# A change to a kernel

A Trainium2 kernel in raw Bass. Each change is traced through the code before it is run; then its result is given, and at the end why.

## The inputs

From the reference program:

~~~python
kernel_name = 'mk_seq_postln_d1_jaxref_r8_4fed11'
~~~

The reference program's inputs, by name, type and shape:

~~~text
L0_attn_x: float32 [4, 512, 256]
L0_attn_W_in: float32 [256, 512]
L0_attn_conv_w: float32 [256, 256, 4]
L0_attn_conv_b: float32 [256]
L0_attn_W_x: float32 [256, 160]
L0_attn_W_dt: float32 [128, 256]
L0_attn_b_dt: float32 [256]
L0_attn_A_log: float32 [256, 16]
L0_attn_D: float32 [256]
L0_attn_W_out: float32 [256, 256]
L0_ffn_w_router: float32 [256]
L0_ffn_wq: float32 [256, 2048]
L0_ffn_bq: float32 [2048]
L0_ffn_wk: float32 [256, 1024]
L0_ffn_bk: float32 [1024]
L0_ffn_wv: float32 [256, 1024]
L0_ffn_bv: float32 [1024]
L0_ffn_wo: float32 [2048, 256]
L0_ffn_w_gate: float32 [256, 1024]
L0_ffn_w_up: float32 [256, 1024]
L0_ffn_w_down: float32 [1024, 256]
L0_ffn_ln1_w: float32 [256]
L0_ffn_ln2_w: float32 [256]
~~~

## The kernel

This version passes the check below. Parts that the changes do not touch are left out, as marked.

~~~python
from contextlib import ExitStack
import numpy as np
import concourse.bass as bass
from concourse import mybir
F32 = mybir.dt.float32
BF16 = mybir.dt.bfloat16
ALU = mybir.AluOpType
ACT = mybir.ActivationFunctionType
AX = mybir.AxisListType
P = 128
HEAD_DIM = 128
N_HEADS = 16
N_KV = 8
CAPACITY = 0.125
ROPE_THETA = 10000.0
LN_EPS = 1e-5
RMS_EPS = 1e-6
# ... lines 18 to 24 stand in the diff
    -24: ("xT0", "xT1"), -23: ("cv0a",), -22: ("cv0b",), -21: ("cv0c",), -20: ("cv0d",), -19: ("cv1a",),
    -18: ("cv1b",), -17: ("cv1c",), -16: ("cv1d",), -13: ("su", "r0", "r1"), -12: ("dt",), -11: ("bc",),
    -10: ("rs", "cr", "dl0", "dl1"), -9: ("s1",), -8: ("s2",), -7: ("s3",), -6: ("s4",), -5: ("s5", "s6"),
    -3: ("du0", "du1"),
}
FIRST_FRONT = ("xT0", "xT1", "cv0a", "cv0b", "cv0c", "cv0d", "cv1a", "cv1b", "cv1c", "cv1d", "su", "dt", "bc",
               "cr", "dl0", "dl1", "rs", "s1", "r0", "r1", "s3")
EARLY = ("xT0", "xT1", "cv0a", "cv0b", "cv0c", "cv0d", "cv1a")
FIRST_BU = ("cv0c", "cv0d")
TAIL_AT = {
    2: ("y0", "y1", "g0", "g1"), 4: ("o0",), 5: ("o1",), 6: ("ls0", "ls1"), 7: ("lp0", "lp1"),
    8: ("la0", "la1"), 9: ("lx0", "lx1", "ld0", "ld1"), 10: ("sb",), 11: ("k0",), 12: ("k1",), 13: ("k2", "k3"),
# ... lines 37 to 59 left out
def block_kernel(nc, x, W_in, conv_w, conv_b, W_x, W_dt, b_dt, A_log, D, W_out, w_router, wq, bq, wk, bk, wv, bv,
                 wo, w_gate, w_up, w_down, ln1_w, ln2_w, inv_freq, out):
    B, L, DM = x.shape
    DIN, NST = A_log.shape
# ... lines 64 to 66 left out
    C = L // P
    KD = DM // P
    K = max(1, int(L * CAPACITY))
    S = B * K
    ST = S // P
    PAD = TAPS - 1
    NCOL = DM + 1
    HQK = N_HEADS + N_KV
# ... lines 75 to 98 left out
        add_rest(("cw", i))
    add_rest("wT")
# ... lines 101 to 107 stand in the diff
        b, n = t // NST, t % NST
        return [(b - 1, piece) for piece in TAIL_AT.get(n, ())] if b >= 1 else []
# ... lines 110 to 160 left out
    with ExitStack() as ctx:
        def sb(name, shape, dt=F32):
            return ctx.enter_context(nc.sbuf_tensor(name, shape, dt))
        def sem(name):
            return ctx.enter_context(nc.semaphore(name))
        bank = [ctx.enter_context(nc.psum_tensor(f"bank{i}", [P, 512], F32)) for i in range(8)]
# ... lines 167 to 176 left out
        def wait_filled(eng, name):
            i, k = fills.at[name]
            eng.wait_ge(filled[i], k + 1)
# ... lines 180 to 184 left out
        ident = sb("ident", [P, P])
        ident16 = sb("ident16", [P, P], BF16)
        ones = sb("ones", [P, P])
        before = sb("before", [P, P])
# ... lines 189 to 207 left out
        front_a, (conv_t, w_in_s, w_inT, spare) = parts("front_a", [(TAPS, KD, DIN), (KD, 2 * DIN), (KD, DM), (KD, DM)])
        conv_x = conv_raw[:].rearrange("p a b -> p (a b)").rearrange("p (t k o) -> p t k o", t=TAPS, k=KD)
        front_b, (pre, sp_e, delta, xsT) = parts("front_b", [(KD, L)] * 4)
# ... lines 211 to 213 left out
        w_out_s = sb("w_out_s", [P, KD, DM])
        NVEC = 5 * KD + N_HEADS + 2 * N_KV
        vec_rows = sb("vec_rows", [NVEC, P])
        vec = sb("vec", [P, NVEC])
# ... lines 218 to 225 stand in the diff
        sin_tab = sb("sin_tab", [P, C, HEAD_DIM])
        copies = [parts(f"copy{i}", [(KD, L)] * 3 + [(C, DM), (KD, L), (C, DM)]) for i in range(2)]
        silu_r, uT, resT, du_rows = ([copies[i][1][j] for i in range(2)] for j in range(4))
        duT, x_rows = copies[0][1][4:]
        dtT = sb("dtT", [P, L])
# ... lines 231 to 250 stand in the diff
        z = sb("z", [P, C, DM])
        compared = z[:].rearrange("p c d -> p (c d)").bitcast(BF16).rearrange("p (c j) -> p c j", c=C)
        stats = sb("stats", [P, C, 6])
# ... lines 254 to 260 stand in the diff
        ranks = sb("ranks", [P, 3, C])
# ... lines 262 to 264 left out
        onehot = sb("onehot", [P, B // 2, C, 2 * K])
# ... lines 266 to 284 left out
        NQK = 4
        qk_raw = state_buf[:, 0:2 * NQK * P].rearrange("p (a b s) -> p a b s", a=NQK, b=2)
        qk_swap = state_buf[:, 2 * NQK * P:4 * NQK * P].rearrange("p (a b s) -> p a b s", a=NQK, b=2)
        probs = y_buf[:, 0:9 * P].rearrange("p (a s) -> p a s", a=3)
        probsT = y_buf[:, 9 * P:15 * P].rearrange("p (a s) -> p a s", a=2)
        x_att = state_buf[:, 0:ST * DM].rearrange("p (t d) -> p t d", t=ST)
# ... lines 291 to 296 stand in the diff
        hT = h_buf[:, ST * DM:].rearrange("p (k s) -> p k s", k=KD)
        in_x = [sem(f"in_x{i}") for i in range(2)]
        in_w = {n: sem(f"in_{n}") for n in ("w_in", "conv0", "conv1", "vec", "w_x", "w_dt", "w_out", "a", "router", "freq",
# ... lines 300 to 302 left out
        a_ready = sem("a_ready")
# ... lines 304 to 318 left out
        delta_ready = sem("delta_ready")
        z_act = sem("z_act")
        z_dve = sem("z_dve")
        bu_filled = sem("bu_filled")
# ... lines 323 to 329 stand in the diff
        g_ready = sem("g_ready")
        var_ready = sem("var_ready")
        rstd_ready = sem("rstd_ready")
        rows_ready = sem("rows_ready")
        x1_ready = sem("x1_ready")
        diag_ready = sem("diag_ready")
        chosen_ready = sem("chosen_ready")
# ... lines 337 to 354 left out
        last_ready = sem("last_ready")
# ... lines 356 to 362 stand in the diff
            def load_x(b):
                if b >= 1:
                    wait_filled(sp, ("xT1", b - 1))
                sp.dma_start(x_rows, x[b].rearrange("(c p) d -> p c d", p=P)).then_inc(in_x[b % 2], 16)
            def load(name, dst, src):
                sp.dma_start(dst, src).then_inc(in_w[name], 16)
            for k in range(KD):
                load(f"conv{k}", conv_raw[:, k, :], conv_w[k * P:(k + 1) * P].rearrange("p i t -> p (i t)"))
            load("w_in", w_in_s, W_in.rearrange("(k p) n -> p k n", p=P))
            load_x(0)
            row = 0
            for v, n in ((conv_b, KD), (b_dt, KD), (D, KD), (ln1_w, KD), (ln2_w, KD), (bq, N_HEADS), (bk, N_KV), (bv, N_KV)):
                load("vec", vec_rows[row:row + n, :], v.rearrange("(r p) -> r p", p=P))
# ... lines 376 to 398 stand in the diff
                    sp.wait_ge(c_staged, 16 * (b + 1))
# ... lines 400 to 431 stand in the diff
            sp.wait_ge(scanned, NU)
# ... lines 433 to 438 stand in the diff
                    sp.dma_start(out[b].rearrange("(c p) d -> p c d", p=P), out_rows[:, b]).then_inc(stored, 16)
            for i in range(2):
                if i == 1:
                    sp.wait_ge(last_ready, 1)
                rows = out[B - 1, 2 * i * P:2 * (i + 1) * P].rearrange("(c p) d -> p c d", p=P)
                sp.dma_start(rows, out_rows[:, B - 1, 2 * i:2 * i + 2]).then_inc(stored, 16)
            sp.wait_ge(stored, 16 * (B + 1))
        @block.tensor
        def _(pe):
# ... lines 448 to 510 left out
            def tail(b, piece):
# ... lines 512 to 535 left out
                elif piece == "pf":
                    pe.wait_ge(chosen_ready, b + 1)
                    mm = pe.matmul(t[:, 0:C], before[:], chosen[:], start=True, stop=True)
                    for w in range(1, C):
                        mm = pe.matmul(t[:, w:C], ones[:], chosen[:, 0:C - w], start=False, stop=True,
                                       skip_group_check=True)
                elif piece == "ga":
# ... lines 543 to 549 stand in the diff
                    for i, tab in enumerate((cos_tab, sin_tab)):
                        for c in range(C):
                            mm = pe.matmul(t[:, i * P:(i + 1) * P], tab[:, c, :], onehot[:, b // 2, c, :],
# ... lines 553 to 578 stand in the diff
                wait_free(pe, name)
# ... lines 580 to 583 left out
            def make_qk(p, j):
                name = ("qk", p, j)
                wait_free(pe, name)
                if j == 0:
                    pe.wait_ge(scanned, NU)
                    pe.wait_ge(in_w["w_qk"], 32)
# ... lines 590 to 596 left out
            def make_v(v):
                p, half = v // 2, v % 2
# ... lines 599 to 606 left out
            for v in range(4):
                o, k0 = v // 2, 2 * (v % 2)
# ... lines 609 to 638 left out
            for piece in EARLY:
                front(1, piece)
                if piece == "cv0b":
                    front(0, "du0")
                    front(0, "du1")
                elif piece in FIRST_BU:
                    turn_bu(FIRST_BU.index(piece))
# ... lines 646 to 653 stand in the diff
                    turn_bu(2 * t + 3)
                for b, piece in fronts(t):
# ... lines 656 to 663 stand in the diff
                elif piece[0] == "v":
# ... lines 665 to 768 left out
        def _(act):
            seq = [0]
            def link(ins):
                seq[0] += 1
                ins.then_inc(act_seq, 1)
                act.wait_ge(act_seq, seq[0])
# ... lines 775 to 779 left out
            def front(b, piece):
# ... lines 781 to 817 left out
                elif piece == "bc":
                    if b >= 1:
                        wait_filled(act, ("cr", b - 1))
# ... lines 821 to 830 left out
                elif piece == "s1":
                    wait_drained(act, ("dl0", b))
                    if b == 0:
                        for h in range(KD):
                            wait_drained(act, (f"dl{h}", 0))
                            link(act.activation(delta[:, h, :], pre[:, h, :], ACT.Abs))
                            act.activation(sp_e[:, h, :], delta[:, h, :], ACT.Exp, scale=-1.0).then_inc(sp_exp, 1)
# ... lines 838 to 844 stand in the diff
                    if b == 0:
                        for h in range(KD):
                            act.wait_ge(sp_one, h + 1)
                            act.activation(delta[:, h, :], sp_w[:, h, :], ACT.Ln).then_inc(sp_log, 1)
# ... lines 849 to 851 left out
                    act.activation(delta, sp_w, ACT.Ln).then_inc(sp_log, KD)
            def rope_tables():
                half = HEAD_DIM // 2
                act.wait_ge(angles, 1)
                ang = z[:, 0:2, :].rearrange("p a b -> p (a b)").rearrange("p (c f) -> p c f", c=C)
                for tab, f0, sign in ((cos_tab, 0, 1.0), (sin_tab, half, -1.0)):
                    act.activation(tab[:, :, 0:half], ang[:, :, f0:f0 + half], ACT.Sin, scale=sign).then_inc(tables, 1)
                    act.activation(tab[:, :, half:], ang[:, :, f0:f0 + half], ACT.Sin).then_inc(tables, 1)
            def tail(b, piece):
                name = (piece, b)
                if piece in ("o0", "o1"):
                    o = int(piece[-1])
                    if b >= 1:
                        act.wait_ge(x1_ready, 2 * b)
                        act.wait_ge(chosen_ready, b)
                    copy_out(name, flat(z[:, 2 * o:2 * o + 2, :]))
# ... lines 868 to 876 stand in the diff
                    r = K * (b % 2)
                    wait_filled(act, name)
                    drain_done(name, act.activation(sel[r:r + K, b // 2, :], at(name)[r:r + K, 0:NCOL], ACT.Copy))
                elif piece == "cs" and b % 2 == 1:
                    wait_filled(act, name)
# ... lines 882 to 905 stand in the diff
                wait_filled(act, name)
                for k in range(KD):
                    last = act.activation(hT[:, k, p * P:(p + 1) * P], at(name)[:, k * P:(k + 1) * P], ACT.Copy,
                                          scale=vec[:, w + k:w + k + 1])
                drain_done(name, last)
            def exchange(p, j):
                name = ("qk", p, j)
# ... lines 913 to 919 stand in the diff
                for i in range(2):
                    w = BQ + 2 * j + i
                    src = at(name)[:, i * P:(i + 1) * P]
                    act.activation(qk_swap[0:mid, i0 % NQK, i, :], src[mid:, :], ACT.Identity, bias=vec[mid:, w:w + 1])
# ... lines 924 to 926 left out
            def copy_v(v):
                if v == 0:
                    wait_filled(act, ("du1", B - 1))
                copy_out(("v", v), v_rows[:, v // 2, (v % 2) * 512:(v % 2 + 1) * 512])
            for v in range(4):
                o, k = v // 2, 2 * (v % 2)
                for t in range(2):
                    name = ("cw", v)
                    wait_filled(act, name)
                    ins = act.activation(conv_t[:, k + t, :, o * P:(o + 1) * P],
                                         at(name)[:, t * KD * P:(t + 1) * KD * P].rearrange("p (i o) -> p i o", i=KD), ACT.Copy)
# ... lines 938 to 948 stand in the diff
                copy_out(("vc", v), conv_x[:, k:k + 2, j, :], at(("vc", v))[:].rearrange("p (t o) -> p t o", t=2))
            for piece in FIRST_FRONT:
                if piece == "s3":
# ... lines 952 to 954 left out
            front(0, "du0")
# ... lines 956 to 973 stand in the diff
                    front(b, piece)
# ... lines 975 to 990 left out
            scale = float(HEAD_DIM) ** -0.5
            for i in range(N_HEADS + LAG_MIX):
                if i < N_HEADS:
# ... lines 994 to 998 left out
                    act.activation(probs[:, h % 3, 0:P], at(("sc", h))[:, 0:P], ACT.Exp, bias=bias[:, h, 0:1],
                                   scale=scale, accum_out=sums[:, h, 0:1])
# ... lines 1001 to 1017 left out
            for b in range(B):
                act.wait_ge(shift_ready, b + 1)
                act.wait_ge(out_rstd, b + 1)
                for c in range(C if b < B - 1 else 2):
                    ins = act.activation(out_rows[:, b, c, :], total[:, b, c, :], ACT.Identity,
                                         scale=rstd[:, b, c:c + 1], bias=shift[:, b, c:c + 1])
                ins.then_inc(out_ready, 1)
        @block.vector
        def _(dve):
            seq = [0]
            def link(ins):
                seq[0] += 1
                ins.then_inc(dve_seq, 1)
                dve.wait_ge(dve_seq, seq[0])
            def scan(u):
                t, j = u // 2, u % 2
# ... lines 1034 to 1048 stand in the diff
                    for h in range(KD):
                        w, e, v = sp_w[:, h, :], sp_e[:, h, :], pre[:, h, :]
# ... lines 1051 to 1055 left out
                    for h in range(KD):
                        dve.wait_ge(sp_log, h + 1)
                        dve.tensor_tensor(delta[:, h, :], delta[:, h, :], sp_e[:, h, :], ALU.add).then_inc(delta_ready, 1)
                        dve.wait_ge(delta_ready, h + 1)
                        dve.sem_inc(sp_max, 1)
                        dve.wait_ge(u_ready, 1)
                        dve.tensor_tensor(duT[:, h, :], delta[:, h, :], uT[0][:, h, :], ALU.mult).then_inc(du_ready, 1)
# ... lines 1063 to 1066 left out
                elif piece == "s5" and b == 1:
                    dve.wait_ge(sp_max, KD * (b + 1))
                    dve.wait_ge(sp_rest, b)
                    dve.tensor_tensor(delta, delta, sp_e, ALU.add).then_inc(delta_ready, KD)
                elif piece == "s6" and b == 1:
                    dve.wait_ge(delta_ready, KD * (b + 1))
                    dve.wait_ge(u_ready, b + 1)
                    wait_filled(dve, ("du1", b - 1))
                    dve.tensor_tensor(duT, delta, uT[b % 2], ALU.mult).then_inc(du_ready, KD)
            def tail(b, piece):
# ... lines 1077 to 1083 stand in the diff
                                             in1=bank[Y_BANK[o]][:], op0=ALU.mult, op1=ALU.add).then_inc(y_taken, 1)
                elif piece in ("ls0", "ls1"):
                    wait_drained(dve, (f"o{o}", b))
                    layer_norm_stats(z[:, 2 * o:2 * o + 2, :], 2 * o, var_ready)
                elif piece in ("lx0", "lx1"):
                    dve.wait_ge(rows_ready, 2 * b + o + 1)
# ... lines 1090 to 1104 stand in the diff
                                          accum_out=ranks[:, 0, c:c + 1])
                    dve.tensor_scalar(compared[:, c, a:], at(name)[:, a:], score, 0.0, ALU.is_gt, ALU.add,
                                      accum_out=ranks[:, 1, c:c + 1])
                    ins = dve.scalar_tensor_tensor(out=junk[:, 1, a:a + P], in0=at(name)[:, a:a + P], scalar=score,
# ... lines 1109 to 1112 left out
                    drain_done(name, ins)
# ... lines 1114 to 1116 left out
                    dve.tensor_scalar(chosen[:], ranks[:, 2, :], float(K), None, ALU.is_lt).then_inc(chosen_ready, 1)
                    dve.wait_ge(chosen_ready, b + 1)
# ... lines 1119 to 1128 left out
            def layer_norm_stats(rows, first, signal, slot=0):
                chunks = range(first, first + rows.shape[1])
                for c in chunks:
                    ins = dve.bn_stats(stats[:, c, :], rows[:, c - first, :])
                link(ins)
                for c in chunks:
                    ins = dve.bn_aggr(mv[:, slot, c, :], stats[:, c, :])
                ins.then_inc(signal, 1)
            def norm_sum(p):
                for b in (2 * p, 2 * p + 1):
                    wait_drained(dve, ("ga", b))
                dve.tensor_tensor_reduce(h_rows[:, p, :], sel[:, p, 0:DM], sel[:, p, 0:DM], 1.0, 0.0, ALU.mult, ALU.add,
                                         ss[:, p:p + 1]).then_inc(sel_stat, 1)
            def norm_rows(p):
                dve.wait_ge(sel_stat, p + 1)
                dve.wait_ge(sel_rstd, p + 1)
                dve.tensor_scalar(h_rows[:, p, :], sel[:, p, 0:DM], rrms[:, p:p + 1], None, ALU.mult).then_inc(h_ready, 1)
            def rotate(p, j):
                name = ("qk", p, j)
                i0 = p * HQK // 2 + j
                if j == 0:
                    wait_drained(dve, ("cs", 2 * p + 1))
# ... lines 1151 to 1157 stand in the diff
                for i in range(2):
                    w = BQ + 2 * j + i
                    ins = dve.scalar_tensor_tensor(out=qk_raw[:, i0 % NQK, i, :], in0=at(name)[:, i * P:(i + 1) * P],
                                                   scalar=vec[:, w:w + 1], in1=cosT[:, tokens], op0=ALU.add, op1=ALU.mult)
                drain_done(name, ins)
                part = qk_swap[:, i0 % NQK]
                dve.tensor_tensor(part, part, sinT[:, tokens].unsqueeze(1).to_broadcast([P, 2, P]), ALU.mult)\
                   .then_inc(rope_parts, 1)
            half = HEAD_DIM // 2
            dve.wait_ge(consts, N_CONST)
            dve.wait_ge(in_w["freq"], 16)
            ang, turns = (z[:, 2 * i:2 * i + 2, :].rearrange("p a b -> p (a b)").rearrange("p (c f) -> p c f", c=C)
                          for i in range(2))
            for c in range(C):
                for f0 in (0, half):
                    ins = dve.tensor_scalar(ang[:, c, f0:f0 + half], freq[:], token_no[:, c:c + 1], None, ALU.mult)
# ... lines 1174 to 1206 left out
            scale = float(HEAD_DIM) ** -0.5
# ... lines 1208 to 1240 left out
            for p in range(ST):
                ins = dve.tensor_tensor(x_att[:, p, :], x_att[:, p, :], sel[:, p, 0:DM], ALU.subtract)
            link(ins)
            for p in range(ST):
                ins = dve.tensor_scalar(x_att[:, p, :], x_att[:, p, :], gate[:, p, 1:2], None, ALU.mult)
# ... lines 1246 to 1255 left out
            def make_change(p):
                wait_filled(dve, ("dn", p))
                drain_done(("dn", p), dve.scalar_tensor_tensor(
                    out=change[:, p, :], in0=at(("dn", p))[:, 0:DM], scalar=gate[:, p, 1:2], in1=x_att[:, p, :],
                    op0=ALU.mult, op1=ALU.add))
                wait_drained(dve, ("dn", p))
# ... lines 1262 to 1271 stand in the diff
                wait_drained(dve, ("put", i))
                layer_norm_stats(total[:, b, c:c + 2, :], c, out_var, b)
            def make_shift(b, chunks=slice(0, C)):
                dve.scalar_tensor_tensor(out=shift[:, b, chunks], in0=mv[:, b, chunks, 0], scalar=-1.0,
                                         in1=rstd[:, b, chunks], op0=ALU.mult, op1=ALU.mult).then_inc(shift_ready, 1)
# ... lines 1277 to 1304 left out
            for c in range(2, C):
                ins = dve.tensor_scalar(out_rows[:, B - 1, c, :], total[:, B - 1, c, :], mv[:, B - 1, c, 0:1],
                                        rstd[:, B - 1, c:c + 1], ALU.subtract, ALU.mult)
            ins.then_inc(last_ready, 1)
        @block.gpsimd
        def _(pool):
            seq = [0]
            def link(ins):
                seq[0] += 1
                ins.then_inc(pool_seq, 1)
                pool.wait_ge(pool_seq, seq[0])
            def const(ins):
                ins.then_inc(consts, 1)
# ... lines 1318 to 1321 left out
            link(pool.memset(causal[:], 0.0))
            const(pool.affine_select(causal[:], causal[:], [[-1, P]], ALU.is_ge, NEG, base=0, channel_multiplier=1))
            const(pool.affine_select(earlier[:], ones[:], [[-1, P]], ALU.is_gt, 0.0, base=0, channel_multiplier=1))
            const(pool.iota(slot_no[:], [[1, K]], base=0, channel_multiplier=0, allow_small_or_imprecise_dtypes=True))
# ... lines 1326 to 1333 stand in the diff
                if piece == "rs":
# ... lines 1335 to 1341 left out
                elif piece == "s2":
                    pool.wait_ge(sp_exp, KD * (b + 1))
                    pool.tensor_scalar(sp_w, sp_e, 1.0, 1.0, ALU.add, ALU.mult).then_inc(sp_one, KD)
# ... lines 1345 to 1349 left out
                elif piece == "s5" and b > 1:
                    pool.wait_ge(sp_rest, b)
                    pool.wait_ge(sp_max, KD * (b + 1))
                    pool.tensor_tensor(delta, delta, sp_e, ALU.add).then_inc(delta_ready, KD)
                    pool.wait_ge(delta_ready, KD * (b + 1))
                elif piece == "s6" and b > 1:
                    pool.wait_ge(u_ready, b + 1)
# ... lines 1357 to 1367 stand in the diff
                return pool.tensor_tensor(dst, dst, half_pow[:, 0:dst.shape[1]], ALU.pow)
            def rms(count, halves):
                pool.wait_ge(sel_stat, count)
                inv_sqrt(rrms[:, halves], ss[:, halves], RMS_EPS, 1.0 / DM).then_inc(sel_rstd, 1)
# ... lines 1372 to 1378 left out
            def tail(b, piece):
                if piece in ("g0", "g1"):
# ... lines 1381 to 1387 left out
                    pool.tensor_tensor(gT[:, :, tokens], gT[:, :, tokens], silu_r[b % 2][:, :, tokens], ALU.mult).then_inc(g_ready, 1)
                elif piece in ("lp0", "lp1"):
# ... lines 1390 to 1392 left out
                    if b >= 1:
                        pool.wait_ge(rows_ready, 2 * b)
# ... lines 1395 to 1399 left out
                elif piece in ("ld0", "ld1"):
                    o = int(piece[-1])
                    pool.wait_ge(x1_ready, 2 * b + o + 1)
# ... lines 1403 to 1409 stand in the diff
            for t in range(B * NST):
# ... lines 1411 to 1459 left out
~~~

## The check

Each version is built for the chip and then run in the instruction-level simulator with its race detector on. The run must end, and the outputs must be finite and agree with the reference within bounds. A version can fail by a data race, a semaphore race, a deadlock, NaN or inf, wrong values, a read of memory that it has not written, or a refusal by the build. The simulator fills memory that was never written with NaN and refuses most reads of bytes that still belong to an earlier tile. The race detector takes semaphore waits and drains, with what follows from them, as order. Queue order serves between TensorE's matmuls and transposes, except in the row-tile case below; on another engine it does not order a compute instruction's write after an earlier compute instruction's read, whatever the distance. It also counts as data races, when nothing orders them, two engines on one PSUM bank and 32-partition quadrant, reads included; two matmuls from different row tiles of one tiling mode into one bank and quadrant; and two Pool instructions in which different Q7 cores both read or both write the same 16 partitions, the cores being counted from each operand's start partition. A wait on an engine's compute instruction covers its earlier compute instructions. Most reads of SBUF or PSUM bytes last written under another tensor's name are refused, padding included.

## Change 1, to the kernel above

~~~diff
--- before.py
+++ after.py
@@ -18,7 +18,6 @@
 ROUND = 1.5 * 2.0**23
 TWO_PI = 2.0 * np.pi
 LAG_TURN, LAG_MIX = 2, 3
-LAG_ADD = 3
 LAG_OUT = (4, 9)
 NEG = -1.0e38
 FRONT_AT = {
@@ -101,7 +100,8 @@
     add_rest("vec")
     for i in range(4):
         add_rest(("vc", i))
-    NPAIR = NST // 2
+    NQ = NST // 4
+    QP = P // 4
     T_LAST = B * NST - 1
     NU = 2 * B * NST
     def tails(t):
@@ -218,8 +218,8 @@
         CB, BDT, DSK, LN1, LN2 = (i * KD for i in range(5))
         BQ = 5 * KD
         BV = BQ + HQK
-        a_exp = sb("a_exp", [P, 2 * KD, NST])
-        a_neg = sb("a_neg", [P, 2 * KD, NPAIR])
+        a_exp = sb("a_exp", [P, 4 * KD, NST])
+        a_neg = sb("a_neg", [P, 4 * KD, NQ])
         router = sb("router", [P, DM])
         freq = sb("freq", [P, HEAD_DIM // 2])
         cos_tab = sb("cos_tab", [P, C, HEAD_DIM])
@@ -231,20 +231,20 @@
         bcT = sb("bcT", [2 * NST, L])
         c_stage = nc.dram_tensor("c_stage", [B, NST, L], F32, kind="Internal").ap()
         b_rows = sb("b_rows", [P, 2, C, NST])
-        fold = sb("fold", [P, P // 2])
-        NDA, NBU, NH, NZ, NCW = 4, 4, 6, 2, 4
+        fold = sb("fold", [P, QP])
+        NDA, NBU, NH, NZ, NCW = 4, 4, 4, 2, 2
+        KB, NDW = 4 * KD, 12
         BU_BANK, Y_BANK = (0, 2, 3, 1), (4, 5)
-        loop_buf = sb("loop_buf", [P, NZ * 2 * C * DM + 2 * 2 * KD * L])
-        zed = loop_buf[:, 0:NZ * 2 * C * DM].rearrange("p (s c k n d) -> p s c k n d", s=NZ, c=C, k=2 * KD, n=2)
-        delta_wide = loop_buf[:, NZ * 2 * C * DM:].rearrange("p (s i l) -> p s i l", s=2, i=2 * KD)
+        Z_ALL = NZ * 4 * C * DM
+        loop_buf = sb("loop_buf", [P, Z_ALL + KB * L])
+        zed = loop_buf[:, 0:Z_ALL].rearrange("p (s c k n d) -> p s c k n d", s=NZ, c=C, k=KB, n=4)
+        delta_wide = [loop_buf[:, Z_ALL + i * L:Z_ALL + (i + 1) * L] for i in range(KB)]
+        delta_wide += [copies[1][0][:, 4 * KD * L + i * L:4 * KD * L + (i + 1) * L] for i in range(NDW - KB)]
         decay = front_a[:, 0:NDA * L].rearrange("p (s l) -> p s l", s=NDA)
         assert TAPS * KD * DIN == NDA * L
-        c_own = sb("c_own", [P, 2 * L])
-        c_wide = [w_inT.rearrange("p k d -> p (k d)"), spare.rearrange("p k d -> p (k d)"), c_own[:, 0:L], c_own[:, L:]]
+        c_wide = [w_inT.rearrange("p k d -> p (k d)"), spare.rearrange("p k d -> p (k d)")]
         state_buf = sb("state", [P, 4 * KD * L])
-        in_buf = state_buf[:].rearrange("p (s j l) -> p s j l", s=4, j=2)
-        in_copy = copies[1][0][:, 4 * KD * L:].rearrange("p (s j l) -> p s j l", s=2, j=2)
-        state = [in_buf[:, i] for i in range(4)] + [in_copy[:, i] for i in range(2)]
+        state = state_buf[:].rearrange("p (s j l) -> p s j l", s=NH, j=2)
         y_buf = state_buf[:, 4 * L:]
         gT_buf = sb("gT", [P, KD * L])
         gT = gT_buf[:].rearrange("p (k l) -> p k l", k=KD)
@@ -254,7 +254,8 @@
         mv = sb("mv", [P, B, C, 2])
         rstd = sb("rstd", [P, B, C])
         shift = sb("shift", [P, B, C])
-        x1 = sb("x1", [P, B * C, NCOL])
+        x1 = sb("x1", [P, C, NCOL])
+        x1_stage = nc.dram_tensor("x1_stage", [B, P, C, DM], F32, kind="Internal").ap()
         junk = sb("junk", [P, 2, L], BF16)
         h_buf = sb("h", [P, ST * DM + KD * S])
         score_diag = sb("score_diag", [P, C, P])
@@ -291,6 +292,7 @@
         gate_s = state_buf[:, ST * DM:ST * DM + 2 * S].rearrange("p (a s) -> p a s", a=2)
         total = loop_buf[:, FC * S:FC * S + B * C * DM].rearrange("p (b c d) -> p b c d", b=B, c=C)
         out_rows = total
+        x1_all = loop_buf[:, HQK * S:HQK * S + B * C * DM].rearrange("p (b c d) -> p b c d", b=B, c=C)
         selT = gT_buf[:].rearrange("p (t l) -> p t l", t=ST)
         change = score_diag[:].rearrange("p a b -> p (a b)").rearrange("p (t d) -> p t d", t=ST)
         h_rows = h_buf[:, 0:ST * DM].rearrange("p (t d) -> p t d", t=ST)
@@ -323,7 +325,9 @@
         weighed = sem("weighed")
         summed = sem("summed")
         y_taken = sem("y_taken")
-        in_delta = [sem(f"in_delta{i}") for i in range(2)]
+        in_delta = [sem(f"in_delta{i}") for i in range(KD)]
+        x1_stored = sem("x1_stored")
+        x1_loaded = sem("x1_loaded")
         c_staged = sem("c_staged")
         in_c = [sem(f"in_c{i}") for i in range(NCW)]
         decay_made = sem("decay_made")
@@ -356,7 +360,7 @@
         stored = sem("stored")
         N_CONST = 11
         def z_count(g, c):
-            return 2 * (c + 1) if g == 0 else C + 2 * C * (g - 1) + 2 * (c + 1)
+            return 4 * (c + 1) if g == 0 else 2 * C + 4 * C * (g - 1) + 4 * (c + 1)
         block = ctx.enter_context(nc.Block())
         @block.sync
         def _(sp):
@@ -376,23 +380,27 @@
                 row += n
             load("w_x", w_x_s[:], W_x.rearrange("(k p) n -> p k n", p=P))
             load("w_dt", w_dt_s[:], W_dt)
-            for i in range(2):
-                load("a", a_exp[i * P // 2:(i + 1) * P // 2, :, :], A_log.rearrange("(k p) n -> p k n", p=P // 2))
+            for i in range(4):
+                load("a", a_exp[i * QP:(i + 1) * QP, :, :], A_log.rearrange("(k p) n -> p k n", p=QP))
             load("freq", freq[:], inv_freq.rearrange("(o n) -> o n", o=1).partition_broadcast(P))
             load("w_out", w_out_s[:], W_out.rearrange("(k p) n -> p k n", p=P))
             load("router", router[:], w_router.rearrange("(o n) -> o n", o=1).partition_broadcast(P))
             load_x(1)
-            def widen_delta(b):
-                if b >= 2:
-                    sp.wait_ge(decay_made, 2 * NST * (b - 1))
-                for h in range(KD):
-                    sp.wait_ge(delta_ready, KD * b + h + 1)
-                    for j in range(2):
-                        for i in range(2):
-                            sp.dma_start(delta_wide[i * P // 2:(i + 1) * P // 2, b % 2, 2 * h + j, :],
-                                         delta[j * P // 2:(j + 1) * P // 2, h, :]).then_inc(in_delta[b % 2], 16)
+            def widen_delta(b, h):
+                sp.wait_ge(delta_ready, KD * b + h + 1)
+                for j in range(4):
+                    slot = KB * b + 4 * h + j
+                    if slot >= NDW:
+                        b0, k0 = (slot - NDW) // KB, (slot - NDW) % KB
+                        sp.wait_ge(decay_made, 2 * NST * b0 + KB * (NQ - 1) + k0 + 1)
+                    for i in range(4):
+                        sp.dma_start(delta_wide[slot % NDW][i * QP:(i + 1) * QP, :],
+                                     delta[j * QP:(j + 1) * QP, h, :]).then_inc(in_delta[h], 16)
+            def store_x1(b):
+                sp.wait_ge(rows_ready, 2 * (b + 1))
+                sp.dma_start(x1_stage[b], x1[:, :, 0:DM]).then_inc(x1_stored, 16)
             def widen_c(g):
-                b, m = g // NPAIR, g % NPAIR
+                b, m = g // NQ, g % NQ
                 if m == 0:
                     wait_drained(sp, ("bc", b))
                     sp.dma_start(c_stage[b], bcT[NST:, :]).then_inc(c_staged, 16)
@@ -400,32 +408,39 @@
                 if g == 0:
                     wait_filled(sp, ("vc", 3))
                 if g >= NCW:
-                    sp.wait_ge(weighed, 2 * (g - NCW + 1))
-                for i in range(2):
-                    sp.dma_start(c_wide[g % NCW][i * P // 2:(i + 1) * P // 2, :],
-                                 c_stage[b, 2 * m + i:2 * m + i + 1, :].partition_broadcast(P // 2)).then_inc(in_c[g % NCW], 16)
+                    sp.wait_ge(weighed, 4 * (g - NCW + 1))
+                for i in range(4):
+                    sp.dma_start(c_wide[g % NCW][i * QP:(i + 1) * QP, :],
+                                 c_stage[b, 4 * m + i:4 * m + i + 1, :].partition_broadcast(QP)).then_inc(in_c[g % NCW], 16)
             for g in range(NCW):
                 widen_c(g)
-            widen_delta(0)
+            widen_delta(0, 0)
+            widen_delta(0, 1)
             load_x(2)
-            for g in range(NCW, B * NPAIR - 3):
-                if g % NPAIR == 0:
-                    widen_delta(g // NPAIR)
-                if g == NPAIR:
-                    load_x(3)
+            for g in range(NCW, B * NQ - 2):
+                b, m = g // NQ, g % NQ
                 widen_c(g)
+                if m == 0:
+                    widen_delta(b, 1)
+                elif m == 2 and b >= 1:
+                    store_x1(b - 1)
+                elif m == 3:
+                    if b == 0:
+                        load_x(3)
+                    widen_delta(b + 1, 0)
+            store_x1(B - 2)
             wait_filled(sp, ("r1", B - 1))
             wait_filled(sp, ("du1", B - 1))
-            sp.wait_ge(in_delta[(B - 1) % 2], 16 * 8 * (B // 2))
+            for h in range(KD):
+                sp.wait_ge(in_delta[h], 16 * 16 * B)
             sp.wait_ge(sp_max, KD * B)
             sp.wait_ge(du_ready, KD * B)
             sp.wait_ge(res_ready, B)
             load("w_v", w_v, wv.rearrange("(k p) n -> p k n", p=P))
-            widen_c(B * NPAIR - 3)
             load("w_o", w_o, wo.rearrange("(h p) n -> p h n", p=P))
-            widen_c(B * NPAIR - 2)
+            widen_c(B * NQ - 2)
             load("w_dn", w_dn, w_down.rearrange("(f p) n -> p f n", p=P))
-            widen_c(B * NPAIR - 1)
+            widen_c(B * NQ - 1)
             wait_drained(sp, ("o1", B - 2))
             load("w_qk", w_qk[:, :, 0:N_HEADS * HEAD_DIM], wq.rearrange("(k p) n -> p k n", p=P))
             load("w_qk", w_qk[:, :, N_HEADS * HEAD_DIM:], wk.rearrange("(k p) n -> p k n", p=P))
@@ -433,6 +448,9 @@
             sp.wait_ge(weighed, B * NST)
             load("w_gu", w_gu[:, :, 0:FF], w_gate.rearrange("(k p) n -> p k n", p=P))
             load("w_gu", w_gu[:, :, FF:], w_up.rearrange("(k p) n -> p k n", p=P))
+            store_x1(B - 1)
+            sp.wait_ge(x1_stored, 16 * B)
+            sp.dma_start(x1_all, x1_stage.rearrange("b p c d -> p b c d")).then_inc(x1_loaded, 16)
             for b in range(B):
                 sp.wait_ge(out_ready, b + 1)
                 if b < B - 1:
@@ -543,7 +561,7 @@
                     pe.wait_ge(onehot_ready, C * (b + 1))
                     r = K * (b % 2)
                     for c in range(C):
-                        mm = pe.matmul(t[r:r + K, 0:NCOL], onehot[:, b // 2, c, r:r + K], x1[:, C * b + c, :],
+                        mm = pe.matmul(t[r:r + K, 0:NCOL], onehot[:, b // 2, c, r:r + K], x1[:, c, :],
                                        start=(c == 0), stop=(c == C - 1))
                 elif piece == "cs":
                     pe.wait_ge(tables, 4)
@@ -553,26 +571,27 @@
                                            start=(c == 0), stop=(c == C - 1))
                 fill_done(name, mm)
             def turn_bu(u):
-                g, k = u // 4, u % 4
+                g, k = u // KB, u % KB
                 if u >= NBU:
                     pe.wait_ge(scanned, u - NBU + 1)
                 for c in range(C):
                     if k == 0:
                         if g == 0 and c >= C // 2:
-                            pe.wait_ge(z_dve, 2 * (c - C // 2 + 1))
+                            pe.wait_ge(z_dve, 4 * (c - C // 2 + 1))
                         else:
                             pe.wait_ge(z_act, z_count(g, c))
                     mm = turn(bank[BU_BANK[u % NBU]][:, c * P:(c + 1) * P],
                               zed[:, g % NZ, c, k].rearrange("p n d -> p (n d)"))
                 mm.then_inc(bu_filled, 1)
-            def add_states(t):
-                b, m, h = t // NST, t % NST // 2, t % 2
+            def add_states(w):
+                b, m, h = 2 * w // NST, 2 * w % NST // 4, w % 2
                 if m == 0 and b >= 1:
                     pe.wait_ge(y_taken, KD * (b - 1) + h + 1)
-                pe.wait_ge(weighed, t + 1)
-                for j in range(2):
-                    mm = pe.matmul(bank[Y_BANK[h]][j * P // 2:(j + 1) * P // 2, :], fold[:], state[t % NH][:, j, :],
-                                   start=(m == 0), stop=(m == NPAIR - 1))
+                pe.wait_ge(weighed, 2 * w + 2)
+                for j in range(4):
+                    mm = pe.matmul(bank[Y_BANK[h]][j * QP:(j + 1) * QP, :], fold[:],
+                                   state[:, (2 * w + j // 2) % NH, j % 2, :], start=(m == 0), stop=(m == NQ - 1),
+                                   tile_position=(0, j * QP))
                 mm.then_inc(summed, 1)
             def rows_to_T(name, count):
                 p = name[1]
@@ -646,8 +665,8 @@
             for t in range(B * NST):
                 if 2 * t + 2 < NU:
                     turn_bu(2 * t + 2)
-                if t >= LAG_ADD:
-                    add_states(t - LAG_ADD)
+                if t % 2 and t >= 3:
+                    add_states((t - 3) // 2)
                 for b, piece in tails(t):
                     tail(b, piece)
                 if 2 * t + 3 < NU:
@@ -656,8 +675,7 @@
                     front(b, piece)
                 if norms(t) == "ht":
                     rows_to_T(("h1T", 0), 1)
-            for t in range(T_LAST - LAG_ADD + 1, T_LAST + 1):
-                add_states(t)
+            add_states(T_LAST // 2)
             for piece in LAST_TAIL:
                 if piece[0] == "q":
                     make_qk(0, int(piece[1:]))
@@ -838,7 +856,8 @@
                         return
                     wait_drained(act, ("dl1", b))
                     act.wait_ge(du_ready, KD * b)
-                    act.wait_ge(in_delta[(b - 1) % 2], 16 * 8 * ((b + 1) // 2))
+                    for h in range(KD):
+                        act.wait_ge(in_delta[h], 16 * 16 * b)
                     link(act.activation(delta, pre, ACT.Abs))
                     act.activation(sp_e, delta, ACT.Exp, scale=-1.0).then_inc(sp_exp, KD)
                 elif piece == "s3":
@@ -868,9 +887,13 @@
                 elif piece in ("la0", "la1"):
                     o = int(piece[-1])
                     act.wait_ge(rstd_ready, 2 * b + o + 1)
+                    if b >= 1:
+                        wait_filled(act, ("ga", b - 1))
+                        act.wait_ge(chosen_ready, b)
+                        act.wait_ge(x1_stored, 16 * b)
                     wait_drained(act, (f"o{o}", b))
                     for c in range(2 * o, 2 * o + 2):
-                        ins = act.activation(x1[:, C * b + c, 0:DM], z[:, c, :], ACT.Identity, scale=rstd[:, 0, c:c + 1],
+                        ins = act.activation(x1[:, c, 0:DM], z[:, c, :], ACT.Identity, scale=rstd[:, 0, c:c + 1],
                                              bias=shift[:, 0, c:c + 1])
                     ins.then_inc(rows_ready, 1)
                 elif piece == "ga":
@@ -882,24 +905,24 @@
                     act.activation(cosT[:, (b // 2) * P:(b // 2 + 1) * P], at(name)[:, 0:P], ACT.Copy)
                     drain_done(name, act.activation(sinT[:, (b // 2) * P:(b // 2 + 1) * P], at(name)[:, P:2 * P], ACT.Copy))
             def make_z(g, c):
-                b, m = g // NPAIR, g % NPAIR
+                b, m = g // NQ, g % NQ
                 if c == 0:
                     for i in range(2):
                         wait_drained(act, (f"du{i}", b))
                     wait_drained(act, ("cr", b))
                     if g >= NZ:
-                        act.wait_ge(bu_filled, 4 * (g - NZ + 1))
-                for i in range(2):
-                    n = 2 * m + i
-                    act.activation(zed[:, g % NZ, c, :, i, :], du_rows[b % 2][:, c, :].rearrange("p (k d) -> p k d", k=2 * KD), ACT.Copy,
+                        act.wait_ge(bu_filled, KB * (g - NZ + 1))
+                for i in range(4):
+                    n = 4 * m + i
+                    act.activation(zed[:, g % NZ, c, :, i, :], du_rows[b % 2][:, c, :].rearrange("p (k d) -> p k d", k=KB), ACT.Copy,
                                    scale=b_rows[:, b % 2, c, n:n + 1]).then_inc(z_act, 1)
             def make_decay(u):
-                b, m, k = u // (2 * NST), u // 4 % NPAIR, u % 4
-                if u % (2 * NST) == 0:
-                    act.wait_ge(in_delta[b % 2], 16 * 8 * (b // 2 + 1))
+                b, m, k = u // (2 * NST), u // KB % NQ, u % KB
+                if m == 0:
+                    act.wait_ge(in_delta[k // 4], 16 * (16 * b + (4 * (k % 4 + 1) if b == 0 else 16)))
                 if u >= NDA:
                     act.wait_ge(scanned, u - NDA + 1)
-                act.activation(decay[:, u % NDA, :], delta_wide[:, b % 2, k, :], ACT.Exp,
+                act.activation(decay[:, u % NDA, :], delta_wide[(KB * b + k) % NDW], ACT.Exp,
                                scale=a_neg[:, k, m:m + 1]).then_inc(decay_made, 1)
             def rows_to_T(name, w):
                 p = name[1]
@@ -913,7 +936,7 @@
                 i0 = p * HQK // 2 + j
                 wait_filled(act, name)
                 if i0 == 0:
-                    act.wait_ge(summed, B * NST)
+                    act.wait_ge(summed, B * NST // 2)
                 if i0 >= NQK:
                     act.wait_ge(roped, i0 - NQK + 1)
                 mid = HEAD_DIM // 2
@@ -938,11 +961,11 @@
                 drain_done(name, ins)
             copy_out("wT", flat(w_inT))
             copy_out("vec", vec[:], at("vec")[:, 0:NVEC])
-            act.wait_ge(in_w["a"], 32)
+            act.wait_ge(in_w["a"], 64)
             link(act.activation(a_exp[:], a_exp[:], ACT.Exp))
-            for i in range(2):
-                half = slice(i * P // 2, (i + 1) * P // 2)
-                act.activation(a_neg[half], a_exp[half].rearrange("p k (m n) -> p k m n", n=2)[:, :, :, i], ACT.Copy,
+            for i in range(4):
+                part = slice(i * QP, (i + 1) * QP)
+                act.activation(a_neg[part], a_exp[part].rearrange("p k (m n) -> p k m n", n=4)[:, :, :, i], ACT.Copy,
                                scale=-1.0).then_inc(a_ready, 1)
             for v in range(4):
                 j, k = v // 2, 2 * (v % 2)
@@ -956,18 +979,15 @@
             front(0, "du1")
             make_z(0, 0)
             make_z(0, 1)
-            act.wait_ge(a_ready, 2)
+            act.wait_ge(a_ready, 4)
             make_decay(0)
             make_decay(1)
             front(1, "cv0d")
             for t in range(B * NST):
-                if t % 2 and t < T_LAST:
-                    make_z(t // 2 + 1, C - 1)
+                if t // 4 + 1 < B * NQ:
+                    make_z(t // 4 + 1, t % 4)
                 for u in range(2 * t + 2, min(2 * t + 4, NU)):
                     make_decay(u)
-                if t % 2 == 0 and t < T_LAST - 1:
-                    for c in range(C - 1):
-                        make_z(t // 2 + 1, c)
                 for b, piece in tails(t):
                     tail(b, piece)
                 for b, piece in fronts(t):
@@ -1034,15 +1054,15 @@
                 dve.wait_ge(bu_filled, u + 1)
                 dve.wait_ge(decay_made, u + 1)
                 if t >= NH and j == 0:
-                    dve.wait_ge(summed, t - NH + 1)
-                dve.tensor_tensor_scan(state[t % NH][:, j, :], decay[:, u % NDA, :], bank[BU_BANK[u % NBU]][:], 0.0,
+                    dve.wait_ge(summed, (t - NH) // 2 + 1)
+                dve.tensor_tensor_scan(state[:, t % NH, j, :], decay[:, u % NDA, :], bank[BU_BANK[u % NBU]][:], 0.0,
                                        ALU.mult, ALU.add).then_inc(scanned, 1)
             def make_z(c):
                 for i in range(2):
                     wait_drained(dve, (f"du{i}", 0))
                 wait_drained(dve, ("cr", 0))
-                for i in range(2):
-                    dve.tensor_scalar(zed[:, 0, c, :, i, :], du_rows[0][:, c, :].rearrange("p (k d) -> p k d", k=2 * KD), b_rows[:, 0, c, i:i + 1], None,
+                for i in range(4):
+                    dve.tensor_scalar(zed[:, 0, c, :, i, :], du_rows[0][:, c, :].rearrange("p (k d) -> p k d", k=KB), b_rows[:, 0, c, i:i + 1], None,
                                       ALU.mult).then_inc(z_dve, 1)
             def front(b, piece):
                 if piece == "s3" and b == 0:
@@ -1077,7 +1097,7 @@
                 o = int(piece[-1]) if piece[-1].isdigit() else 0
                 name = (piece, b)
                 if piece in ("y0", "y1"):
-                    dve.wait_ge(summed, NST * (b + 1) - 1 + o)
+                    dve.wait_ge(summed, NST // 2 * (b + 1) - 1 + o)
                     if b >= 1:
                         wait_filled(dve, ("o1", b - 1))
                     dve.scalar_tensor_tensor(out=gT[:, o, :], in0=uT[b % 2][:, o, :], scalar=vec[:, DSK + o:DSK + o + 1],
@@ -1090,15 +1110,15 @@
                     if b == 0:
                         dve.wait_ge(in_w["router"], 16)
                     for c in range(2 * o, 2 * o + 2):
-                        ins = dve.tensor_tensor_reduce(junk[:, c % 2, (c // 2) * DM:(c // 2 + 1) * DM], x1[:, C * b + c, 0:DM],
-                                                       router[:], 1.0, 0.0, ALU.mult, ALU.add, x1[:, C * b + c, DM:DM + 1])
+                        ins = dve.tensor_tensor_reduce(junk[:, c % 2, (c // 2) * DM:(c // 2 + 1) * DM], x1[:, c, 0:DM],
+                                                       router[:], 1.0, 0.0, ALU.mult, ALU.add, x1[:, c, DM:DM + 1])
                     ins.then_inc(x1_ready, 1)
                 elif piece in ("k0", "k1", "k2", "k3"):
                     c = o
                     name = ("sb", b)
                     wait_filled(dve, name)
                     dve.wait_ge(x1_ready, 2 * (b + 1))
-                    score = x1[:, C * b + c, DM:DM + 1]
+                    score = x1[:, c, DM:DM + 1]
                     a = c * P
                     if c:
                         dve.tensor_scalar(compared[:, c, 0:a], at(name)[:, 0:a], score, 0.0, ALU.is_ge, ALU.add,
@@ -1151,7 +1171,7 @@
                 dve.wait_ge(swapped, i0 + 1)
                 wait_filled(dve, name)
                 if i0 == 0:
-                    dve.wait_ge(summed, B * NST)
+                    dve.wait_ge(summed, B * NST // 2)
                 if i0 >= NQK:
                     dve.wait_ge(roped, i0 - NQK + 1)
                 tokens = slice(p * P, (p + 1) * P)
@@ -1262,10 +1282,12 @@
                 dve.sem_inc(change_ready, 1)
             def add_up(i):
                 b, c = i // 2, 2 * (i % 2)
+                if i == 0:
+                    dve.wait_ge(x1_loaded, 16)
                 wait_filled(dve, ("put", i))
                 src = at(("put", i))[:].rearrange("p (c d) -> p c d", c=2)
                 drain_done(("put", i), dve.scalar_tensor_tensor(
-                    out=total[:, b, c:c + 2, :], in0=x1[:, 2 * i:2 * i + 2, 0:DM], scalar=2.0, in1=src,
+                    out=total[:, b, c:c + 2, :], in0=x1_all[:, b, c:c + 2, :], scalar=2.0, in1=src,
                     op0=ALU.mult, op1=ALU.add))
             def sum_up(i):
                 b, c = i // 2, 2 * (i % 2)
@@ -1326,8 +1348,12 @@
             const(pool.iota(token_no[:], [[P, C]], base=0, channel_multiplier=1, allow_small_or_imprecise_dtypes=True))
             const(pool.memset(half_pow[:], -0.5))
             const(pool.memset(sums[:], 0.0))
-            link(pool.affine_select(fold[:], ones[:, 0:P // 2], [[-1, P // 2]], ALU.is_equal, 0.0, base=0, channel_multiplier=1))
-            const(pool.affine_select(fold[:], fold[:], [[-1, P // 2]], ALU.not_equal, 1.0, base=-P // 2, channel_multiplier=1))
+            link(pool.affine_select(fold[:], ones[:, 0:QP], [[-1, QP]], ALU.is_equal, 0.0, base=0, channel_multiplier=1))
+            for i in range(1, 4):
+                ins = pool.affine_select(fold[:], fold[:], [[-1, QP]], ALU.not_equal, 1.0, base=-i * QP, channel_multiplier=1)
+                if i < 3:
+                    link(ins)
+            const(ins)
             const(pool.memset(ranks[:, 0, 0:1], 0.0))
             pool.memset(xT[:, :, 0:PAD], 0.0).then_inc(conv_pad, 1)
             def front(b, piece):
@@ -1357,11 +1383,11 @@
                     wait_filled(pool, ("du1", b - 1))
                     pool.tensor_tensor(duT, delta, uT[b % 2], ALU.mult).then_inc(du_ready, KD)
             def weigh(t):
-                g, h = t // 2, t % 2
-                if h == 0:
-                    pool.wait_ge(in_c[g % NCW], 32 * (g // NCW + 1))
+                g = t // 4
+                if t % 4 == 0:
+                    pool.wait_ge(in_c[g % NCW], 64 * (g // NCW + 1))
                 pool.wait_ge(scanned, 2 * t + 2)
-                pool.tensor_tensor(state[t % NH], state[t % NH], c_wide[g % NCW].unsqueeze(1).to_broadcast([P, 2, L]),
+                pool.tensor_tensor(state[:, t % NH], state[:, t % NH], c_wide[g % NCW].unsqueeze(1).to_broadcast([P, 2, L]),
                                    ALU.mult).then_inc(weighed, 1)
             def inv_sqrt(dst, var, eps, scale=1.0):
                 link(pool.tensor_scalar(dst, var, scale, eps, ALU.mult, ALU.add))
@@ -1403,7 +1429,7 @@
                     if b >= 1:
                         wait_filled(pool, ("sb", b - 1))
                     for c in range(2 * o, 2 * o + 2):
-                        pool.tensor_scalar(score_diag[:, c, :], ident[:], x1[:, C * b + c, DM:DM + 1], 1.0,
+                        pool.tensor_scalar(score_diag[:, c, :], ident[:], x1[:, c, DM:DM + 1], 1.0,
                                            ALU.mult, ALU.mult).then_inc(diag_ready, 1)
             for piece in FIRST_FRONT:
                 front(0, piece)
~~~

### Trace

**Step 1. Hunks in order.**
- LAG_ADD goes; NQ = NST//4 and QP = 32 arrive. The input shapes give DM = 256, KD = 2, L = 512, C = 4, NST = 16 and B = 4, so NQ = 4 and NU = 128.
- a_exp/a_neg are widened. fold becomes [P, 32]. NH goes 6→4 and NCW 4→2; KB = 8 and NDW = 12. loop_buf is enlarged, four new delta_wide slots lie in copies[1], and state becomes one buffer.
- x1 shrinks to one block, backed by DRAM x1_stage and the view x1_all.
- in_delta is now indexed by h; x1_stored, x1_loaded and a new z_count appear.
- sync: the `a` loads, widen_delta(b, h), store_x1, widen_c in four parts, and a new order.
- PE: ga, turn_bu, add_states at 32-row column tiles.
- Act: s1 waits, la waits, make_z, make_decay, a_neg, loop order.
- DVE: scan, make_z, y, lx, k and add_up. Pool: fold, weigh, ld.

**Step 2. Space and views.** In fp32 elements per partition, loop_buf goes 8192→12288 (+4096), c_own −1024, x1 −3084, fold −32, a_exp +64 and a_neg 0. The net is +20 elements, or 80 bytes. copies[1] holds 3·1024 + 1024 + 1024 + 1024 = 6144, and the four new slots take 4096..6143, which is in bounds. x1_all spans 6144..10239 of 12288.

**Step 3. fold and add_states.** fold[p, c] is 1 where p − c is 0, 32, 64 or 96, with a link between the dependent selects, and const is incremented once for it as before. The output [32, 512] starts at partition 32j with tile_position (0, 32j). These are column tiles of the same rows, one per quadrant, so `start=(m == 0)` clears only its own quadrant. For w = 0 the slots are 0,0,1,1 and k = 0..3; for w = 1 they are 2,2,3,3. In make_z, zed k is a 32-channel block of DM, so w % 2 matches Y_BANK[h]. The wait `weighed >= 2w+2` covers both slots.

**Step 4. State reuse.** At t = 4, scan waits summed ≥ 1 (w = 0 read slots 0 and 1). At t = 5 it waits (5−4)//2+1 = 1, also slot 1. At t = 63 it waits 30, so w = 29 has read t = 58, 59. PE adds w = 0 at t = 3, before turn_bu for t = 4's successors. No cycle appears here.

**Step 5. c_wide.** For g = 2 the wait is weighed ≥ 4, the whole of g = 0. in_c[g % 2] receives 4·16 = 64 per g, and pool waits 64·(g//2+1). Refill g+2 is issued only after pool consumed g, so only one group of increments is in flight per semaphore. That is the correct full-count form.

**Step 6. x1 reuse.** For b ≥ 1, la waits for ga filled, chosen_ready b and x1_stored 16b. ga reads x1, the k pieces read the score before chosen_ready, and ld precedes sb. store_x1(b) waits rows_ready ≥ 2(b+1), and Act writes again only after 16(b+1). x1_stored therefore has one store in flight. The final load waits 64 = 16·4. The 0:DM store and the lx write of column DM touch different bytes.

**Step 7. Delta slot reuse.** widen_delta(1,0) uses slots 8..11 freely. widen_delta(1,1) gives slots 12..15, b0 = 0, k0 = 0..3, and waits decay_made ≥ 25..28. Decay u = 24..27 was the last reader of those slots. widen_delta(2,0) gives slots 16..19, k0 = 4..7, and waits 29..32. The reuse counts are exact.

**Step 8. in_delta[h], first block.** widen_delta(0,0) issues, for j = 0..3 and i = 0..3, sixteen DMAs with `.then_inc(in_delta[h], 16)`. For b = 0 no wait stands between them, since `slot >= NDW` is false for slots 0..7. The total is 256. make_decay reads only part of it:
`act.wait_ge(in_delta[k // 4], 16 * (16 * b + (4 * (k % 4 + 1) if b == 0 else 16)))`.
For u = 0, k = 0 it waits 64; u = 1 waits 128; u = 2 waits 192; u = 3 waits 256. Do the first 64 counts have to come from j = 0? Nothing forces it. The Trainium skill's page "DMA: Bandwidth & Descriptors" says completion is not FIFO per issuing engine, and that DMAs in flight on one semaphore can fill each other's count. Any mix of sixteen engine increments per DMA can reach 64 while delta_wide[0] is still being written. The wait can be met by different increments, and the following activation reads slot 0. The same holds for h = 1 at k = 4, 5, 6. The old code waited 16·8, the full count.

**Step 9. in_delta for b ≥ 1.** For b = 1 the wait is 16·32 = 512, the full total, and the s1 waits of 256·b are full too. Only b = 0 has partial thresholds.

**Step 10. make_z counts and order on Act.** z_count(1, 0) = 8+4 = 12: Act gave 4·2 = 8 in g = 0, so this is right. z(1, 3) is made at Act t = 3, and PE's turn_bu(8) at t = 3 needs it, which is satisfiable. Now g = 4, the first group of b = 1: `make_z(t // 4 + 1, t % 4)` reaches it at t = 12, c = 0, where Act waits for du0/du1 of b = 1 to be drained. FRONT_AT puts du0 and du1 at −3, which is t = 13 if counted from b·16. The old order made this group at t = 14. Act calls `front(0, "du0")` itself, which suggests that Act drains du. If so, Act at t = 12 waits for its own work at t = 13, a hang. The bodies of fronts(t) and of Act's du branch are left out, so this remains strongly suspected, not proven.

**Step 11. Remaining places.** a_ready rises to 4 and in_w["a"] to 64, matching four loads and four activations; 32-partition starts are aligned. y waits 8(b+1)−1+o: for b = 0, o = 0 that is 7, the w = 6 sum, the last for h = 0. The i0 == 0 waits of 32 equal the number of add_states.

**Step 12. Weighing.** Two faults stand. The partial in_delta waits are met at the first make_decay(0), before the loop, and rest wholly on printed lines. The possible Act self-wait comes only at t = 12 and rests partly on omitted lines. The expected result is a semaphore race on in_delta[0], with the hang as the next candidate.

Verdict before the run: it fails with a semaphore race (chance of passing: 10 in 100).

### Result

The version failed with a semaphore race.

~~~text
SemaphoreRace: Activation (I-2546) waits for semaphore $158 in_delta0 >= 64, which can be met by SP (I-88) (incremented it to 16), SP (I-89) (incremented it to 32), SP (I-90) (incremented it to 48), SP (I-91) (incremented it to 64) and also by SP (I-93) (incremented it to 96), SP (I-94) (incremented it to 112), SP (I-95) (incremented it to 128), SP (I-96) (incremented it to 144): on hardware the wait may pass after either.
~~~

## Trying a fix

Step 8 found it: Activation's I-2546 is the `in_delta0 >= 64` wait for u = 0, which SP's I-88 to I-91 or I-93 to I-96 can meet. Every first-block wait needs the full 256. Step 10's likely self-wait, at t = 12, is mended too.

~~~diff
--- before.py
+++ after.py
@@ -920,5 +920,5 @@
                 b, m, k = u // (2 * NST), u // KB % NQ, u % KB
                 if m == 0:
-                    act.wait_ge(in_delta[k // 4], 16 * (16 * b + (4 * (k % 4 + 1) if b == 0 else 16)))
+                    act.wait_ge(in_delta[k // 4], 16 * 16 * (b + 1))
                 if u >= NDA:
                     act.wait_ge(scanned, u - NDA + 1)
@@ -985,6 +985,13 @@
             front(1, "cv0d")
             for t in range(B * NST):
-                if t // 4 + 1 < B * NQ:
-                    make_z(t // 4 + 1, t % 4)
+                g = t // 4 + 1
+                if g < B * NQ:
+                    if g % NQ:
+                        make_z(g, t % 4)
+                    elif t % 4 == 2:
+                        for c in range(C - 1):
+                            make_z(g, c)
+                    elif t % 4 == 3:
+                        make_z(g, C - 1)
                 for u in range(2 * t + 2, min(2 * t + 4, NU)):
                     make_decay(u)
~~~

Sixteen DMAs give 256 per half and block, so no partial count remains; later increments follow `delta_ready`, hence the s1 wait for the full total. A block's first z group now comes at t = 14 and 15, after du at -3 and still ahead of `turn_bu(32)`; `z_count` keeps its order. No space changes. The main risks are the 32-row `tile_position`, aliases on left-out lines around `x1_all`, and a hidden wait cycle through `store_x1`. Chance of passing: 62 in 100.

The patched version passed the check.

The run confirms that the patched version meets the check, though it was not run on a chip. The full-count wait cures the fault. It gives up the partial thresholds, so the first decay of each half waits for all sixteen DMAs of that half. No run tested the z hunk alone. It rests on step 10's reading of left-out lines, so neither the self-wait nor its mending is proven.

## Why change 1 failed

The deciding rule is in the message, and the Trainium skill's page "DMA: Bandwidth & Descriptors" agrees: DMAs sharing a semaphore can fill each other's count, so when nothing orders them, only the full count of all in flight says that one has landed. A chip could read stale data, so this is harm. The kernel before the change waited for `16 * 8` per block, all eight of its DMAs.

The trace in hindsight. The forecast was right, and step 8 decided it. Step 10's hang rested on the unprinted bodies of `fronts` and Act's du branch. It was never run alone: the first result stops at the race, and the patched version moves `make_z(4, 0)` to t = 14. The hang is likely real, since Act's `make_z(4, 0)` at t = 12 would precede its own du work at t = 13, but it remains open.

To carry over. When a wait on a DMA semaphore counts only some of the transfers that raise it, check that each increment left out of the count is ordered after the wait, or after the increments that the wait counts; otherwise the wait does not say which transfer landed.
